# A change to a kernel

A Trainium2 kernel in raw Bass. Each change is traced through the code before it is run; then its result is given, and at the end why.

## The inputs

From the reference program:

~~~python
kernel_name = 'mk_perceiver_d1_seqx_r2_8ba40d'
~~~

The reference program's inputs, by name, type and shape:

~~~text
x: float32 [1, 256, 512]
ctx_1024: float32 [1, 25088, 512]
L0_xattn_w_q: float32 [512, 512]
L0_xattn_w_k: float32 [512, 512]
L0_xattn_w_v: float32 [512, 512]
L0_xattn_w_o: float32 [512, 512]
L0_attn_Wq_down: float32 [512, 1024]
L0_attn_Wk_down: float32 [512, 1024]
L0_attn_Wv_down: float32 [512, 1024]
L0_attn_Wq_up_c: float32 [64, 16]
L0_attn_Wq_up_e: float32 [64, 16]
L0_attn_Wk_up_c: float32 [64, 16]
L0_attn_Wk_up_e: float32 [64, 16]
L0_attn_Wv_up: float32 [64, 32]
L0_attn_Wc: float32 [512, 512]
L0_ffn_clip_x: float32 [1]
L0_ffn_clip_down: float32 [1]
L0_ffn_w_gate: float32 [1408, 512]
L0_ffn_w_up: float32 [1408, 512]
L0_ffn_w_down: float32 [512, 1408]
~~~

## The kernel

This version passes the check below. Parts that the changes do not touch are left out, as marked.

~~~python
from contextlib import ExitStack
import concourse.bass as bass
from concourse import mybir
F32 = mybir.dt.float32
F32R = mybir.dt.float32r
BF16 = mybir.dt.bfloat16
ALU = mybir.AluOpType
ACT = mybir.ActivationFunctionType
AX = mybir.AxisListType
P = 128
D = 512
T = 256
H = 16
DH = D // H
C = D // P
QT = T // P
BK = 512
KT = BK // P
HG = H // C
HP = 2 * HG
STEPS = HP * QT
ROWS = 3 * DH
L = 64
I = 1408
IT = I // P
HIDDEN_PARTS = ((0, 3), (3, 7), (7, IT))
QMAX = 127.0
ROUND = 1.5 * 2 ** 23
EPS = 1e-5
WEIGHT_STEPS = 7
FAR = 3.0e38
def need(engine, semaphore, value):
    if not isinstance(value, int) or value > 0:
        engine.wait_ge(semaphore, value)
def perceiver_layer(nc, x, ctx, wq, wk, wv, wo, wq_down, wk_down, wv_down, wq_up_c, wq_up_e, wk_up_c, wk_up_e,
                    wv_up, wc, clip_x, clip_down, w_gate_up, w_down, identity, cos, sin, mask, turned_dram,
                    rows_dram, inverse_dram, integers_dram, scales_dram, out):
    NB = ctx.shape[0]
    HALVES = 2 * NB
    ROUNDS = (2, (HALVES - 3) // 4)
    LAST = HALVES + 2
    with ExitStack() as stack:
        def sem(name):
            return stack.enter_context(nc.semaphore(name))
        def psum(name):
            return stack.enter_context(nc.psum_tensor(name, [P, 2, 512], F32))
        place = [(nc.sbuf_base + 31) // 32 * 32]
        def sb(name, shape, dtype, at=None):
            size = 1
            for n in shape[1:]:
                size *= n
            size = (size * (2 if dtype == BF16 else 4) + 31) // 32 * 32
            if at is None:
                at = place[0]
                place[0] += size
            return nc.alloc_sbuf_tensor_at(name, shape, dtype, offset=at)
        ident = sb("ident", [P, P], F32)
        small = sb("small", [P, 128], F32)
# ... lines 59 to 100 left out
        spot = [wk_at]
        def over(name, shape, dtype=F32, at=None):
            size = 4 if dtype == F32 else 2
            for n in shape[1:]:
                size *= n
            if at is None:
                at = spot[0]
                spot[0] += size
            return sb(name, shape, dtype, at=at)
        wo_sb = over("wo_sb", [P, C, D])
        down_at = spot[0]
        v_down_at = probs_at + 6 * C * I
        down_sb = [over("down_sb0", [P, C, H * L]), over("down_sb1", [P, C, H * L]),
                   over("down_sb2", [P, C, H * L], at=v_down_at)]
        gate_t = over("gate_t", [P, C, I], BF16)
        wc_sb = over("wc_sb", [P, C, D])
        up_sb = [over(f"up_sb{i}", [P, 2 * DH]) for i in range(3)]
        turn_sb = [over(f"turn_sb{i}", [P, 2 * DH]) for i in range(2)]
        cos_sb = over("cos_sb", [P, T])
        sin_sb = over("sin_sb", [P, T])
        mask_sb = over("mask_sb", [P, QT, T])
        ident_bf = over("ident_bf", [P, P], BF16)
        assert spot[0] <= k_hi_at
        spot[0] = k_hi_at
        x1 = over("x1", [P, QT, D])
        rot_plain = over("rot_plain", [P, C, T])
        rot_turned = over("rot_turned", [P, C, T], at=spot[0])
        normed1 = over("normed1", [P, QT, D])
        normed1_t = over("normed1_t", [P, C, T])
        silu = over("silu", [P, IT, T], at=spot[0])
        hidden = over("hidden", [P, IT, T], at=spot[0] + 4 * IT * T)
        latent = [over(f"latent{i}", [P, H // 2, T]) for i in range(3)]
        assert 8 * IT * T <= 12 * (H // 2) * T and spot[0] <= probs_at
        q_masked = over("q_masked", [P, HG, C, T], at=down_at)
        spot[0] = down_at + 16384
        y_t = over("y_t", [P, C, T])
        masked = [over(f"masked{i}", [P, QT, T]) for i in range(2)]
        att = [over(f"att{i}", [P, QT, T]) for i in range(2)]
        att_t = [over(f"att_t{i}", [P, QT, T]) for i in range(2)]
        k_t = over("k_t", [P, C, T], at=o_acc_at)
        v_nat = over("v_nat", [P, QT, D], at=o_acc_at + 4096)
        spot[0] = probs_at
        down_raw = over("down_raw", [P, C, I])
        down_q = over("down_q", [P, C, I], BF16)
        spot[0] = v_down_at + 4 * C * H * L
        assert spot[0] >= k_stack_at + 4 * H * BK
# ... lines 147 to 157 left out
        ps_proj = psum("ps_proj")
        ps_tile = psum("ps_tile")
        ps_unit = psum("ps_unit")
        ps_out = psum("ps_out")
# ... lines 162 to 226 left out
        blocks_turned = sem("blocks_turned")
        attended_projected = sem("attended_projected")
        x1_made = sem("x1_made")
        normed1_made = sem("normed1_made")
        normed1_turned = sem("normed1_turned")
        normed1_t_made = sem("normed1_t_made")
        latent_projected = sem("latent_projected")
        latent_made = sem("latent_made")
        q_masked_zeroed = sem("q_masked_zeroed")
        up_projected = sem("up_projected")
        rotated = sem("rotated")
        v_up_projected = sem("v_up_projected")
        v_nat_made = sem("v_nat_made")
        head_scored = sem("head_scored")
        head_masked = sem("head_masked")
        head_maxed = sem("head_maxed")
        head_exped = sem("head_exped")
        head_inverted = sem("head_inverted")
        head_normed = sem("head_normed")
        head_turned = sem("head_turned")
        head_t_made = sem("head_t_made")
        att_t_zeroed = sem("att_t_zeroed")
        head_used = sem("head_used")
        y_made = sem("y_made")
# ... lines 251 to 277 left out
        def halves(engine, body):
            for h in range(4 * ROUNDS[0]):
                body(h, h % 4, h // 4)
            with engine.Fori(*ROUNDS) as m:
                for r in range(4):
                    body(4 * m + r, r, m)
            for h in range(4 * ROUNDS[1], LAST + 1):
                body(h, h % 4, h // 4)
# ... lines 286 to 288 left out
        def turn_groups():
            groups = []
            for turn in turns:
                last = groups[-1] if groups else []
                if last and len(last) < 8 and last[0][1] is turn[1] and last[0][3] == turn[3]:
                    last.append(turn)
                else:
                    groups.append([turn])
            return groups
        TURNS = len(turn_groups())
        GATE_TURNS = sum(group[0][0] is gate_q for group in turn_groups())
        EARLY_TURNS = 3 * GATE_TURNS // 2
        def gate_turn(h, s):
            n = STEPS * (h - HALVES - 1) + s - STEPS // 2 if isinstance(h, int) else -1
            return n // 3 if n >= 0 and n % 3 == 0 and n // 3 < GATE_TURNS else None
        def turn_source(n):
            return turn_banks[n % 2][:, 0:P * len(turn_groups()[n])]
        def turn_target(n):
            _, dst, t, c = turn_groups()[n][0]
            return dst[:, c, P * t:P * (t + len(turn_groups()[n]))]
        def latent_banks(i):
            return (ps_unit, ps_out) if i == 1 else (ps_proj, ps_tile)
        def head_bank(h):
            return (ps_proj, ps_tile)[h % 4 // 2][:, h % 2, :]
        def head_stats(h, what, t):
            at = 32 + 8 * (h % 2) + 2 * what + t
            return small[:, at:at + 1]
        def hidden_bank(it):
            return (ps_proj, ps_tile)[it % 4 // 2]
        def weight_round(m):
            return not isinstance(m, int) or 1 <= m <= 2 * IT
        def in_range(h, first, last):
            return not isinstance(h, int) or first <= h <= last
        def stacked_count(r, m, back):
            return 3 * HG // 2 * 16 * (m + (r - back) // 4 + 1)
        @block.sync
        def _(sync):
            sync.dma_start(tokens[:], x).then_inc(tokens_landed, 16)
            sync.dma_start(ident[:], identity).then_inc(tokens_landed, 16)
            sync.dma_start(wk_raw[:], wk).then_inc(wk_landed, 16)
            sync.dma_start(ctx_raw[:], ctx[0]).then_inc(ctx_landed, 16)
# ... lines 330 to 333 left out
            for r, part in enumerate((q_hi, q_lo, q_hi)):
                for j in range(HG):
                    sync.dma_start(q_stack[DH * r:DH * (r + 1), j::HG, :].bitcast(F32),
                                   part[DH * j:DH * (j + 1), :, :].bitcast(F32)).then_inc(q_stacked, 16)
            def spread_row(rows, chunk, landed):
                sync.dma_start(
                    alpha_cols[:, chunk, :],
                    bass.AP(tensor=rows.tensor, offset=chunk * HG * T, ap=[[T, HG], [0, DH], [1, T]])
                ).then_inc(landed, 16)
            def half(h, r, m):
# ... lines 344 to 375 left out
                if in_range(h, 0, HALVES - 1):
                    need(sync, unit_scored, STEPS * (h - 3))
                    sync.wait_ge(k_hi_made, 2 * h + 2)
                    for row, part in ((0, k_hi), (1, k_hi), (2, k_lo)):
                        if row == 2:
                            sync.wait_ge(k_lo_made, 2 * h + 2)
                        for j in range(HG):
                            sync.dma_start(
                                k_stack[r // 2][DH * row:DH * (row + 1), HP * eta + j:HP * (eta + 1):HG, :]
                                .bitcast(F32), part[DH * j:DH * (j + 1), :, :].bitcast(F32)).then_inc(k_stacked[j // 2][r], 16)
                if in_range(h, 2, HALVES + 1):
                    done = h - 2
# ... lines 388 to 425 left out
            sync.dma_start(scales_dram.rearrange("c p -> p c"), small[:, 86:86 + C],
                           allow_slow_non_contiguous=True).then_inc(down_scales_stored, 16)
            sync.wait_ge(down_scales_stored, 16)
            sync.dma_start(down_scale_row[:], scales_dram.rearrange("c p -> (c p)").partition_broadcast(P)
# ... lines 430 to 436 left out
        def _(pool):
            nc.gpsimd.memset(o_acc[:], 0.0).then_inc(zeroed, 1)
            pool.wait_ge(zeroed, 1)
            nc.gpsimd.memset(k_stack[0][ROWS:ROWS + 2, :, :].bitcast(F32), 1.0).then_inc(ones_made, 1)
            def split_low(blk, parity, c):
                pool.wait_ge(ctx_hi_made, C * blk + c + 1)
                need(pool, v_projected, KT * (blk - 1))
                nc.gpsimd.tensor_tensor(ctx_lo[parity][:, c, :], ctx_raw[:, c, :],
                                        ctx_hi[parity][:, c, :].bitcast(F32), ALU.subtract
                                        ).then_inc(ctx_lo_made, 1)
            pool.wait_ge(ones_made, 1)
            for c in range(C):
                split_low(0, 0, c)
            pool.wait_ge(w_lo_made, 2)
            pool.wait_ge(q_projected, 1)
            pool.wait_ge(ctx_lo_made, C)
            nc.gpsimd.memset(k_stack[1][ROWS:ROWS + 2, :, :].bitcast(F32), 1.0).then_inc(ones_made, 1)
            pool.wait_ge(ones_made, 2)
            def half(h, r, m):
                for a in range(2):
                    if in_range(h, 3, LAST):
                        group = 2 * (h - 3) + a
                        chunk = 2 * ((r + 1) % 2) + a
                        pool.wait_ge(alpha_landed[(r + 1) % 2], 32 * (2 * m + (r - 3) // 2 + 1))
                        need(pool, out_added, group - 3)
                        if isinstance(h, int) and h == 3 and a == 0:
                            pool.wait_ge(zeroed, 1)
                        nc.gpsimd.tensor_tensor(o_acc[:, chunk, :], o_acc[:, chunk, :],
                                                alpha_cols[:, chunk, :], ALU.mult).then_inc(out_scaled, 1)
                if r % 2 == 1 and in_range(h, 1, HALVES - 3):
                    for c in range(C):
                        split_low(2 * m + r // 2 + 1, (r // 2 + 1) % 2, c)
            halves(pool, half)
            for i in range(2):
                pool.wait_ge(row_amax_made, i + 1)
                nc.gpsimd.partition_all_reduce(small[:, 22 + i:23 + i], small[:, 20 + i:21 + i], P,
                                               bass.bass_isa.ReduceOp.max).then_inc(amax_made, 1)
        @block.scalar
        def _(act):
            act.wait_ge(root_asked, 1)
            nc.scalar.activation(small[:, 4:6], small[:, 2:4], ACT.Sqrt).then_inc(root_taken, 1)
            def half(h, r, m):
                if r == 3 and weight_round(m):
                    act.wait_ge(weight_steps, WEIGHT_STEPS * m)
                    nc.scalar.dma_start(integers_dram[m - 1], weight_int[:]).then_inc(weight_stored, 16)
                for s in range(STEPS):
                    if in_range(h, 3, LAST):
                        unit = STEPS * (h - 3) + s
                        pair = (STEPS // 2) * (h - 3) + s // 2
                        act.wait_ge(unit_scored, unit + 1)
                        need(act, pair_used, pair - 3)
                        nc.scalar.activation(probs[:, (s // 2) % KT, s % 2, :], ps_unit[:, s % 2, :],
                                             ACT.Exp).then_inc(unit_exped, 1)
                    if in_range(h, 1, HALVES):
                        tile = STEPS * (h - 1) + s
                        eta = (r - 1) % 2
                        act.wait_ge(tile_maxed, tile + 1)
                        if s == 0:
                            need(act, sums_updated, h - 2)
# ... lines 496 to 498 left out
                    if s == 1 and in_range(h, 2, HALVES + 1):
                        act.wait_ge(diffs_made, h - 1)
                        need(act, stats_turned, h - 2)
                        need(act, sums_scaled, 2 * (h - 2))
                        nc.scalar.activation(stats[:, 4:6, :], diffs[:], ACT.Exp).then_inc(diffs_exped, 1)
            halves(act, half)
            def move_turns(first, last):
                for n in range(first, last):
                    act.wait_ge(ffn_turned, n + 1)
                    nc.scalar.copy(turn_target(GATE_TURNS + n), turn_source(GATE_TURNS + n)
                                   ).then_inc(ffn_t_made, 1)
            move_turns(0, 1)
            act.wait_ge(root_asked, 2)
            nc.scalar.activation(small[:, 4:6], small[:, 2:4], ACT.Sqrt).then_inc(root_taken, 1)
            move_turns(1, EARLY_TURNS - GATE_TURNS)
            for i in range(3):
                for j, bank in enumerate(latent_banks(i)):
                    act.wait_ge(latent_projected, 2 * i + j + 1)
                    nc.scalar.copy(latent[i][:, 4 * j:4 * j + 4, :].rearrange("p c t -> p (c t)"),
                                   bank[:].rearrange("p b n -> p (b n)")).then_inc(latent_made, 1)
            act.wait_ge(clip_asked, 1)
            nc.scalar.activation(small[:, 18:20], small[:, 16:18], ACT.Exp, scale=-1.0).then_inc(clip_exped, 1)
            act.wait_ge(v_up_projected, 1)
            nc.scalar.copy(v_nat[:], ps_out[:]).then_inc(v_nat_made, 1)
            for h in range(H + 1):
                if h < H:
                    for t in range(QT):
                        act.wait_ge(head_maxed, h + 1)
                        need(act, head_turned, h - 1)
                        nc.scalar.activation(att[h % 2][:, t, :], masked[h % 2][:, t, :], ACT.Exp,
                                             bias=head_stats(h, 0, t), accum_out=head_stats(h, 1, t)
                                             ).then_inc(head_exped, 1)
                if h > 0:
                    act.wait_ge(head_turned, h)
                    need(act, head_used, h - 2)
                    b = (h - 1) % 2
                    nc.scalar.copy(att_t[b][:, 0, :], ps_unit[:, b, 0:T]).then_inc(head_t_made, 1)
                    nc.scalar.copy(att_t[b][:, 1, P:T], ps_unit[:, b, T:T + P]).then_inc(head_t_made, 1)
            move_turns(EARLY_TURNS - GATE_TURNS, EARLY_TURNS - GATE_TURNS + 3)
            act.wait_ge(root_asked, 3)
            nc.scalar.activation(small[:, 4:6], small[:, 2:4], ACT.Sqrt).then_inc(root_taken, 1)
            move_turns(EARLY_TURNS - GATE_TURNS + 3, TURNS - GATE_TURNS)
            act.wait_ge(scales_made, 1)
            for it in range(IT):
                act.wait_ge(ffn_up_projected, it + 1)
                nc.scalar.activation(silu[:, it, :], hidden_bank(it)[:, it % 2, 0:T], ACT.Silu,
                                     scale=small[:, 64 + it:65 + it]).then_inc(silu_made, 1)
        @block.vector
        def _(dve):
            steps = [0]
            def own(instruction):
                steps[0] += 1
                instruction.then_inc(chain, 1)
                dve.wait_ge(chain, steps[0])
            def split_high(blk, parity, c):
                dve.wait_ge(ctx_landed, 16 * (blk + 1))
                need(dve, v_projected, KT * (blk - 1))
                nc.vector.tensor_copy(ctx_hi[parity][:, c, :], ctx_raw[:, c, :]).then_inc(ctx_hi_made, 1)
            def own_all(instructions):
                for instruction in instructions:
                    steps[0] += 1
                    instruction.then_inc(chain, 1)
                dve.wait_ge(chain, steps[0])
            def layer_norm(source, result, count, add=None):
                variance, root, new = small[:, 2:4], small[:, 4:6], small[:, 6:8]
                parts, moments = small[:, 110:122], small[:, 122:126]
# ... lines 565 to 570 left out
                own_all([nc.vector.bn_aggr(moments[:, 2 * t:2 * (t + 1)], parts[:, 6 * t:6 * (t + 1)])
                         for t in range(QT)])
                nc.vector.tensor_scalar(variance, moments[:, 1:4:2], EPS, None, ALU.add).then_inc(root_asked, 1)
                dve.wait_ge(root_taken, count)
                own(nc.vector.reciprocal(new, root))
# ... lines 576 to 588 left out
            for raw, landed, hi, lo, i in ((wk_raw, wk_landed, wk_hi, wk_lo, 0),
# ... lines 590 to 595 left out
                if i == 0:
# ... lines 597 to 599 left out
                    nc.vector.tensor_copy(normed_t[:].rearrange("p c t -> p (c t)"),
                                          ps_unit[:].rearrange("p b n -> p (b n)")).then_inc(normed_t_made, 1)
            dve.wait_ge(q_projected, 1)
            nc.vector.tensor_scalar(q_nat[:].rearrange("p c t -> p (c t)"),
# ... lines 604 to 610 left out
            def move_y(chunk):
                dve.wait_ge(head_used, HG * (chunk + 1))
                nc.vector.tensor_copy(y_t[:, chunk, :], ps_out[:, chunk % 2, 0:T]).then_inc(y_made, 1)
            def to_integers(result, scratch, values, inverse):
                own(nc.vector.tensor_scalar(scratch, values, inverse, QMAX, ALU.mult, ALU.min))
                own(nc.vector.tensor_scalar(scratch, scratch, -QMAX - 1.0, ROUND, ALU.max, ALU.add))
                own(nc.vector.tensor_scalar(result, scratch, ROUND, None, ALU.subtract))
            def quantise_rows(raw, result, tiles, at, done):
                scale = small[:, at:at + tiles]
                own(nc.vector.tensor_reduce(scale, raw[:], AX.X, ALU.max, apply_absolute_value=True))
                own(nc.vector.tensor_scalar(scale, scale, 1.0 / QMAX, None, ALU.mult))
                own(nc.vector.reciprocal(small[:, 100:100 + tiles], scale))
                for t in range(tiles):
                    own(nc.vector.tensor_scalar(raw[:, t, :], raw[:, t, :], small[:, 100 + t:101 + t], QMAX,
                                                ALU.mult, ALU.min))
                own(nc.vector.tensor_scalar(raw[:], raw[:], -QMAX - 1.0, ROUND, ALU.max, ALU.add))
                own(nc.vector.tensor_scalar(result[:], raw[:], ROUND, None, ALU.subtract))
                nc.vector.engine_nop().then_inc(done, 1)
            def scale_of(i):
                dve.wait_ge(amax_made, i + 1)
                scale = small[:, 24 + i:25 + i]
                own(nc.vector.tensor_tensor(scale, small[:, 18 + i:19 + i], small[:, 22 + i:23 + i], ALU.mult))
                own(nc.vector.tensor_scalar(scale, scale, 1.0 / QMAX, None, ALU.mult))
                own(nc.vector.reciprocal(small[:, 26 + i:27 + i], scale))
            def k_high(h, r, m, a):
                dve.wait_ge(k_projected, 2 * h + a + 1)
                for late in range(2):
                    need(dve, k_stacked[late][(r - 1) % 4], stacked_count(r, m, 1))
                nc.vector.tensor_copy(k_hi[:, a, :], ps_proj[:, a, :]).then_inc(k_hi_made, 1)
            def k_low(h, a):
                dve.wait_ge(k_hi_made, 2 * h + a + 1)
                nc.vector.tensor_tensor(k_lo[:, a, :], ps_proj[:, a, :], k_hi[:, a, :].bitcast(F32),
                                        ALU.subtract).then_inc(k_lo_made, 1)
            def v_copy(h, r, m, a):
                dve.wait_ge(v_projected, 2 * h + a + 1)
                need(dve, pair_used, STEPS * (2 * m + r // 2 - 1))
                nc.vector.tensor_copy(v_sb[r // 2 % 2][:, 2 * (r % 2) + a, :], ps_proj[:, a, :]
                                      ).then_inc(v_made, 1)
            def add_out(group, chunk):
                dve.wait_ge(pair_used, KT * (group + 1))
                dve.wait_ge(out_scaled, group + 1)
                nc.vector.tensor_tensor(o_acc[:, chunk, :], o_acc[:, chunk, :],
                                        ps_out[:, chunk % 2, 0:T], ALU.add).then_inc(out_added, 1)
            def half(h, r, m):
                eta = r % 2
                done = h - 2
                now, before = (r // 2 + 1) % 2, r // 2
                for s in range(STEPS):
                    if in_range(h, 1, HALVES):
                        tile = STEPS * (h - 1) + s
                        dve.wait_ge(tile_scored, tile + 1)
                        nc.vector.tensor_reduce(block_neg_max[:, (r - 1) % 2, s:s + 1], ps_tile[:, s % 2, :],
                                                AX.X, ALU.max, negate=True).then_inc(tile_maxed, 1)
                    if s in (4, 8) and in_range(h, 0, HALVES - 1):
                        k_high(h, r, m, s // 4 - 1)
# ... lines 666 to 695 left out
                    if s == 6 and in_range(h, 2, HALVES + 1):
                        dve.wait_ge(tile_summed, STEPS * (h - 1))
                        need(dve, sums_updated, done)
                        nc.vector.tensor_tensor(sum_parts[:, 0, :], row_sum[:, eta, :], stats[:, 4, :],
                                                ALU.mult).then_inc(sums_scaled, 1)
                        nc.vector.tensor_tensor(sum_parts[:, 1, :], block_sum[:, eta, :], stats[:, 5, :],
                                                ALU.mult).then_inc(sums_scaled, 1)
                        dve.wait_ge(sums_scaled, 2 * (done + 1))
                        nc.vector.tensor_tensor(row_sum[:, eta, :], sum_parts[:, 0, :], sum_parts[:, 1, :],
                                                ALU.add).then_inc(sums_updated, 1)
                    if s == 8 and isinstance(h, int) and h == HALVES + 1:
                        dve.wait_ge(sums_updated, HALVES)
# ... lines 708 to 711 left out
                    if s == 2 and isinstance(h, int) and h == HALVES + 1:
                        dve.wait_ge(v_projected, 2 * HALVES)
                        own_all([nc.vector.memset(w[:], 0.0) for w in up_sb + turn_sb])
                        nc.vector.engine_nop().then_inc(blocks_zeroed, 1)
                        nc.vector.tensor_copy(ident_bf[:], ident[:]).then_inc(ident_bf_made, 1)
                    n = gate_turn(h, s - 1)
                    if n is not None:
# ... lines 719 to 751 left out
            dve.wait_ge(out_added, 2 * HALVES)
            nc.vector.tensor_tensor(o_acc[:], o_acc[:], alpha_cols[:], ALU.mult).then_inc(out_divided, 1)
            def residual(projected):
                def add(t):
                    dve.wait_ge(projected, t + 1)
                    own(nc.vector.tensor_tensor(x1[:, t, :], x1[:, t, :], ps_proj[:, t, :], ALU.add))
                return add
            dve.wait_ge(x_again, 16)
            layer_norm(x1, normed1, 2, residual(attended_projected))
            nc.vector.engine_nop().then_inc(normed1_made, 1)
            dve.wait_ge(normed1_turned, 1)
            nc.vector.tensor_copy(normed1_t[:].rearrange("p c t -> p (c t)"),
                                  ps_unit[:].rearrange("p b n -> p (b n)")).then_inc(normed1_t_made, 1)
            dve.wait_ge(attn_landed, 16 * 16)
            for w, turned in zip(up_sb, turn_sb):
                for k in range(2):
                    rows, e = slice(L * k, L * (k + 1)), DH * k + DH // 2
                    own(nc.vector.tensor_scalar(turned[rows, e:e + DH // 2:2], w[rows, e + 1:e + DH // 2:2], -1.0,
                                                None, ALU.mult))
                    own(nc.vector.tensor_copy(turned[rows, e + 1:e + DH // 2:2], w[rows, e:e + DH // 2:2]))
            nc.vector.engine_nop().then_inc(blocks_turned, 1)
            dve.wait_ge(ffn_landed, 16 * 3)
            quantise_rows(down_raw, down_q, C, 86, down_quantised)
            nc.vector.engine_nop().then_inc(clip_asked, 1)
            dve.wait_ge(clip_exped, 1)
            own(nc.vector.tensor_scalar(small[:, 18:20], small[:, 18:20], 1.0, None, ALU.add))
            own(nc.vector.reciprocal(small[:, 18:20], small[:, 18:20]))
            dve.wait_ge(latent_projected, 2)
            own(nc.vector.memset(q_masked[:], 0.0))
            dve.wait_ge(latent_projected, 4)
            for b in range(2):
                own(nc.vector.memset(att_t[b][:, 1, 0:P], 0.0))
            for i, scale in ((0, DH ** -0.5), (1, 1.0)):
                plain, turned = (ps_unit, ps_out) if i == 0 else (ps_proj, ps_tile)
                dve.wait_ge(up_projected, i + 1)
                for c in range(C):
                    nc.vector.scalar_tensor_tensor(rot_plain[:, c, :], plain[:, c // 2, T * (c % 2):T * (c % 2 + 1)],
                                                   scale, cos_sb[:], ALU.mult, ALU.mult)
                for c in range(C):
                    last = nc.vector.scalar_tensor_tensor(rot_turned[:, c, :],
                                                          turned[:, c // 2, T * (c % 2):T * (c % 2 + 1)],
                                                          scale, sin_sb[:], ALU.mult, ALU.mult)
                own(last)
                if i == 0:
                    for j in range(HG):
                        rows = slice(DH * j, DH * (j + 1))
                        last = nc.vector.tensor_tensor(q_masked[rows, j, :, :], rot_plain[rows, :, :],
                                                       rot_turned[rows, :, :], ALU.add)
                    last.then_inc(rotated, 1)
                    dve.wait_ge(rotated, 1)
                else:
                    nc.vector.tensor_tensor(k_t[:], rot_plain[:], rot_turned[:], ALU.add).then_inc(rotated, 1)
            for h in range(H + 1):
                if h < H:
                    b = h % 2
                    dve.wait_ge(head_scored, h + 1)
                    need(dve, head_exped, 2 * (h - 1))
                    nc.vector.tensor_tensor(masked[b][:].rearrange("p t k -> p (t k)"), head_bank(h),
                                            mask_sb[:].rearrange("p t k -> p (t k)"), ALU.add
                                            ).then_inc(head_masked, 1)
                    dve.wait_ge(head_masked, h + 1)
                    nc.vector.tensor_reduce(small[:, 32 + 8 * b:34 + 8 * b], masked[b][:], AX.X, ALU.max,
                                            negate=True).then_inc(head_maxed, 1)
                if h > 0:
                    b = (h - 1) % 2
                    dve.wait_ge(head_exped, 2 * h)
                    nc.vector.reciprocal(small[:, 36 + 8 * b:38 + 8 * b], small[:, 34 + 8 * b:36 + 8 * b]
                                         ).then_inc(head_inverted, 1)
                    dve.wait_ge(head_inverted, h)
                    for t in range(QT):
                        nc.vector.tensor_scalar(att[b][:, t, 0:P * (t + 1)], att[b][:, t, 0:P * (t + 1)],
                                                head_stats(h - 1, 2, t), None, ALU.mult).then_inc(head_normed, 1)
                if h % HG == 2 and h > HG:
                    move_y(h // HG - 1)
            move_y(C - 1)
            layer_norm(x1, normed1, 3, residual(y_projected))
            nc.vector.engine_nop().then_inc(normed2_made, 1)
            nc.vector.tensor_reduce(small[:, 20:21], normed1[:], AX.XY, ALU.max, apply_absolute_value=True
                                    ).then_inc(row_amax_made, 1)
            scale_of(0)
            nc.vector.tensor_scalar(small[:, 64:64 + 2 * IT], weight_scales[:], small[:, 24:25], None, ALU.mult
                                    ).then_inc(scales_made, 1)
            dve.wait_ge(scales_made, 1)
# ... lines 835 to 847 left out
            dve.wait_ge(hidden_maxed, IT)
            nc.vector.tensor_reduce(small[:, 21:22], small[:, 94:94 + IT], AX.X, ALU.max).then_inc(row_amax_made, 1)
            scale_of(1)
            for first, last in HIDDEN_PARTS:
# ... lines 852 to 855 left out
            for t in range(QT):
                dve.wait_ge(ffn_down_projected, t + 1)
                own(nc.vector.scalar_tensor_tensor(y2[:, t, :], ps_out[:, t, :], small[:, 25:26], down_scale_row[:],
                                                   ALU.mult, ALU.mult))
                nc.vector.tensor_tensor(x1[:, t, :], x1[:, t, :], y2[:, t, :], ALU.add).then_inc(result_made, 1)
        @block.tensor
        def _(pe):
# ... lines 863 to 879 left out
            SPLIT = (0, 4, 8, 11, 12)
# ... lines 881 to 917 left out
            def turn_group(n, done):
                for k, (src, _, t, c) in enumerate(turn_groups()[n]):
                    last = nc.tensor.transpose(turn_banks[n % 2][:, P * k:P * (k + 1)],
                                               src[:, t, P * c:P * (c + 1)], ident_bf[:])
                last.then_inc(done, 1)
# ... lines 923 to 990 left out
            def turn_weights(first, last):
                for n in range(first - GATE_TURNS, last - GATE_TURNS):
                    need(pe, ffn_t_made, n - 1)
                    turn_group(n + GATE_TURNS, ffn_turned)
# ... lines 995 to 1004 left out
            def turn_rows(rows, done):
                for c in range(C):
                    for t in range(QT):
                        last = nc.tensor.transpose(
                            ps_unit[:, c // 2, T * (c % 2) + P * t:T * (c % 2) + P * (t + 1)],
                            rows[:, t, P * c:P * (c + 1)], ident[:])
                last.then_inc(done, 1)
# ... lines 1012 to 1016 left out
            for i in range(3):
                for b, banks in enumerate(latent_banks(i)):
# ... lines 1019 to 1021 left out
                    for lc in range(4):
                        for c in range(C):
                            at = P * (4 * b + lc)
                            last = nc.tensor.matmul(banks[:, lc // 2, T * (lc % 2):T * (lc % 2 + 1)],
                                                    down_sb[i][:, c, at:at + P], normed1_t[:, c, :],
                                                    start=(c == 0), stop=(c == C - 1))
                    last.then_inc(latent_projected, 1)
            pe.wait_ge(blocks_turned, 1)
            for i in range(2):
                pe.wait_ge(latent_made, (4, 6)[i])
                for w, banks in ((up_sb[i], latent_banks(1 - i)[0]), (turn_sb[i], latent_banks(1 - i)[1])):
                    for hp in range(H // 2):
                        c, k = hp // 2, hp % 2
                        last = nc.tensor.matmul(banks[2 * DH * k:2 * DH * (k + 1), c // 2, T * (c % 2):T * (c % 2 + 1)],
                                                w[:], latent[i][:, hp, :], start=True, stop=True)
                last.then_inc(up_projected, 1)
            pe.wait_ge(rotated, 1)
            for t in range(QT):
                for hp in range(H // 2):
                    last = nc.tensor.matmul(ps_out[:, t, 2 * DH * hp:2 * DH * (hp + 1)],
                                            latent[2][:, hp, P * t:P * (t + 1)], up_sb[2][:],
                                            start=True, stop=True)
            last.then_inc(v_up_projected, 1)
            def head_scores(h):
                c, j = h // HG, h % HG
                need(pe, head_masked, h - 3)
                for t in range(QT):
                    last = nc.tensor.matmul(head_bank(h)[:, T * t:T * (t + 1)],
                                            q_masked[:, j, c, P * t:P * (t + 1)], k_t[:, c, :],
                                            start=True, stop=True)
                last.then_inc(head_scored, 1)
            def head_turns(h):
                pe.wait_ge(head_normed, 2 * (h + 1))
                need(pe, head_t_made, 2 * (h - 1))
                for n, (kt, t) in enumerate(((0, 0), (0, 1), (1, 1))):
                    last = nc.tensor.transpose(ps_unit[:, h % 2, P * n:P * (n + 1)],
                                               att[h % 2][:, t, P * kt:P * (kt + 1)], ident[:])
                last.then_inc(head_turned, 1)
            def head_output(h):
                c, j = h // HG, h % HG
                pe.wait_ge(head_t_made, 2 * (h + 1))
                if j == 0:
                    need(pe, y_made, c - 1)
                for kt in range(QT):
                    last = nc.tensor.matmul(ps_out[DH * j:DH * (j + 1), c % 2, 0:T],
                                            v_nat[:, kt, DH * h:DH * (h + 1)], att_t[h % 2][:, kt, :],
                                            start=(kt == 0), stop=(kt == QT - 1))
                last.then_inc(head_used, 1)
            pe.wait_ge(rotated, 2)
            pe.wait_ge(v_nat_made, 1)
            for h in range(H + 3):
                if h < H:
                    head_scores(h)
                if 2 <= h < H + 2:
                    head_turns(h - 2)
                if h >= 3:
                    head_output(h - 3)
            pe.wait_ge(y_made, C)
            for t in range(QT):
                for c in range(C):
                    last = nc.tensor.matmul(ps_proj[:, t, :], y_t[:, c, P * t:P * (t + 1)], wc_sb[:, c, :],
                                            start=(c == 0), stop=(c == C - 1))
                last.then_inc(y_projected, 1)
            pe.wait_ge(down_quantised, 1)
            pe.wait_ge(head_masked, H)
            turn_weights(EARLY_TURNS, TURNS - 3)
            pe.wait_ge(normed2_made, 1)
            turn_rows(normed1, x_turned)
            turn_weights(TURNS - 3, TURNS)
            pe.wait_ge(x_q_made, 1)
            pe.wait_ge(ffn_t_made, TURNS - GATE_TURNS)
            for it in range(IT):
                need(pe, hidden_made, it - 3)
                for k, w in enumerate((gate_t, up_t)):
                    for c in range(C):
                        last = nc.tensor.matmul(hidden_bank(it)[:, it % 2, T * k:T * (k + 1)],
                                                w[:, c, P * it:P * (it + 1)], x_q[:, c, :],
                                                start=(c == 0), stop=(c == C - 1))
# ... lines 1100 to 1108 left out
def rope_tables():
    import numpy as np
    inv = (1.0 / np.float32(10000.0) ** (np.arange(0, DH // 2, 2, dtype=np.float32) / np.float32(DH // 2))).astype(np.float32)
    angle = (np.arange(T, dtype=np.float32)[:, None] * inv[None, :]).astype(np.float32)
    angle = np.concatenate((angle, angle), axis=1).T
    cos = np.concatenate((np.ones((DH // 2, T), np.float32), np.cos(angle)))
    sin = np.concatenate((np.zeros((DH // 2, T), np.float32), np.sin(angle)))
    return np.tile(cos, (HG, 1)).astype(np.float32), np.tile(sin, (HG, 1)).astype(np.float32)
def kernel(**inputs):
    import numpy as np
    import concourse.bacc as bacc
    from concourse.bass_utils import run_bass_kernel_spmd
    def a(name):
        return np.asarray(inputs[name])
    def chunked(w):
        return np.ascontiguousarray(w.reshape(-1, P, w.shape[1]).transpose(1, 0, 2))
    token = np.arange(T)
    causal = np.where(token[None, :] <= token[:, None], 0.0, -FAR).astype(np.float32)
    cos, sin = rope_tables()
    arrays = {
        "x": chunked(a("x")[0]),
        "ctx": np.ascontiguousarray(a("ctx_1024")[0].reshape(-1, BK, C, P).transpose(0, 3, 2, 1)),
        "wq": chunked(a("L0_xattn_w_q").T), "wk": chunked(a("L0_xattn_w_k").T),
        "wv": chunked(a("L0_xattn_w_v").T), "wo": chunked(a("L0_xattn_w_o").T),
        "wq_down": chunked(a("L0_attn_Wq_down")), "wk_down": chunked(a("L0_attn_Wk_down")),
        "wv_down": chunked(a("L0_attn_Wv_down")),
        "wq_up_c": a("L0_attn_Wq_up_c"), "wq_up_e": a("L0_attn_Wq_up_e"),
        "wk_up_c": a("L0_attn_Wk_up_c"), "wk_up_e": a("L0_attn_Wk_up_e"),
        "wv_up": a("L0_attn_Wv_up"), "wc": chunked(a("L0_attn_Wc")),
        "clip_x": a("L0_ffn_clip_x"), "clip_down": a("L0_ffn_clip_down"),
        "w_gate_up": np.concatenate((a("L0_ffn_w_gate"), a("L0_ffn_w_up"))).reshape(2 * IT, P, D),
        "w_down": chunked(a("L0_ffn_w_down")),
        "identity": np.eye(P, dtype=np.float32), "cos": cos, "sin": sin, "mask": chunked(causal),
    }
    nc = bacc.Bacc("TRN2", target_bir_lowering=False, num_devices=1)
    aps = {n: nc.dram_tensor(f"in_{n}", v.shape, F32, kind="ExternalInput").ap() for n, v in arrays.items()}
    turned = nc.dram_tensor("turned_stats", (P, 6 * STEPS), F32, kind="Internal").ap()
    rows = nc.dram_tensor("rows", (H, T), F32, kind="Internal").ap()
    inverse = nc.dram_tensor("inverse_sums", (H, T), F32, kind="Internal").ap()
    integers = nc.dram_tensor("integer_weights", (2 * IT, P, D), BF16, kind="Internal").ap()
    scales = nc.dram_tensor("down_scales", (C, P), F32, kind="Internal").ap()
    out = nc.dram_tensor("out_0", (P, QT, D), F32, kind="ExternalOutput").ap()
# ... lines 1151 to 1154 left out
    got = result.results[0]["out_0"].reshape(P, QT, D)
    return np.ascontiguousarray(got.transpose(1, 0, 2)).reshape(1, T, D)
~~~

## The check

Each version is built for the chip and then run in the instruction-level simulator with its race detector on. The run must end, and the outputs must be finite and agree with the reference within bounds. A version can fail by a data race, a semaphore race, a deadlock, NaN or inf, wrong values, a read of memory that it has not written, or a refusal by the build. The simulator fills memory that was never written with NaN and refuses most reads of bytes that still belong to an earlier tile.

## Change 1, to the kernel above

~~~diff
--- before.py
+++ after.py
@@ -118,7 +118,8 @@
         turn_sb = [over(f"turn_sb{i}", [P, 2 * DH]) for i in range(2)]
         cos_sb = over("cos_sb", [P, T])
         sin_sb = over("sin_sb", [P, T])
-        mask_sb = over("mask_sb", [P, QT, T])
+        mask_sb = over("mask_sb", [P, P])
+        mask_bf = over("mask_bf", [P, P], BF16)
         ident_bf = over("ident_bf", [P, P], BF16)
         assert spot[0] <= k_hi_at
         spot[0] = k_hi_at
@@ -134,7 +135,6 @@
         q_masked = over("q_masked", [P, HG, C, T], at=down_at)
         spot[0] = down_at + 16384
         y_t = over("y_t", [P, C, T])
-        masked = [over(f"masked{i}", [P, QT, T]) for i in range(2)]
         att = [over(f"att{i}", [P, QT, T]) for i in range(2)]
         att_t = [over(f"att_t{i}", [P, QT, T]) for i in range(2)]
         k_t = over("k_t", [P, C, T], at=o_acc_at)
@@ -233,12 +233,13 @@
         latent_projected = sem("latent_projected")
         latent_made = sem("latent_made")
         q_masked_zeroed = sem("q_masked_zeroed")
+        q_plain_read = sem("q_plain_read")
+        mask_made = sem("mask_made")
         up_projected = sem("up_projected")
         rotated = sem("rotated")
         v_up_projected = sem("v_up_projected")
         v_nat_made = sem("v_nat_made")
         head_scored = sem("head_scored")
-        head_masked = sem("head_masked")
         head_maxed = sem("head_maxed")
         head_exped = sem("head_exped")
         head_inverted = sem("head_inverted")
@@ -310,6 +311,8 @@
             return (ps_unit, ps_out) if i == 1 else (ps_proj, ps_tile)
         def head_bank(h):
             return (ps_proj, ps_tile)[h % 4 // 2][:, h % 2, :]
+        def head_tile(h, t):
+            return head_bank(h)[:, P * t:P * (2 * t + 1)]
         def head_stats(h, what, t):
             at = 32 + 8 * (h % 2) + 2 * what + t
             return small[:, at:at + 1]
@@ -467,6 +470,9 @@
                     for c in range(C):
                         split_low(2 * m + r // 2 + 1, (r // 2 + 1) % 2, c)
             halves(pool, half)
+            pool.wait_ge(latent_projected, 2)
+            nc.gpsimd.memset(q_masked[:], 0.0).then_inc(q_masked_zeroed, 1)
+            pool.wait_ge(q_masked_zeroed, 1)
             for i in range(2):
                 pool.wait_ge(row_amax_made, i + 1)
                 nc.gpsimd.partition_all_reduce(small[:, 22 + i:23 + i], small[:, 20 + i:21 + i], P,
@@ -519,13 +525,13 @@
             act.wait_ge(clip_asked, 1)
             nc.scalar.activation(small[:, 18:20], small[:, 16:18], ACT.Exp, scale=-1.0).then_inc(clip_exped, 1)
             act.wait_ge(v_up_projected, 1)
-            nc.scalar.copy(v_nat[:], ps_out[:]).then_inc(v_nat_made, 1)
+            nc.scalar.copy(v_nat[:], ps_unit[:]).then_inc(v_nat_made, 1)
             for h in range(H + 1):
                 if h < H:
                     for t in range(QT):
-                        act.wait_ge(head_maxed, h + 1)
+                        act.wait_ge(head_maxed, 2 * (h + 1))
                         need(act, head_turned, h - 1)
-                        nc.scalar.activation(att[h % 2][:, t, :], masked[h % 2][:, t, :], ACT.Exp,
+                        nc.scalar.activation(att[h % 2][:, t, 0:P * (t + 1)], head_tile(h, t), ACT.Exp,
                                              bias=head_stats(h, 0, t), accum_out=head_stats(h, 1, t)
                                              ).then_inc(head_exped, 1)
                 if h > 0:
@@ -770,14 +776,13 @@
                                                 None, ALU.mult))
                     own(nc.vector.tensor_copy(turned[rows, e + 1:e + DH // 2:2], w[rows, e:e + DH // 2:2]))
             nc.vector.engine_nop().then_inc(blocks_turned, 1)
+            nc.vector.tensor_copy(mask_bf[:], mask_sb[:]).then_inc(mask_made, 1)
             dve.wait_ge(ffn_landed, 16 * 3)
             quantise_rows(down_raw, down_q, C, 86, down_quantised)
             nc.vector.engine_nop().then_inc(clip_asked, 1)
             dve.wait_ge(clip_exped, 1)
             own(nc.vector.tensor_scalar(small[:, 18:20], small[:, 18:20], 1.0, None, ALU.add))
             own(nc.vector.reciprocal(small[:, 18:20], small[:, 18:20]))
-            dve.wait_ge(latent_projected, 2)
-            own(nc.vector.memset(q_masked[:], 0.0))
             dve.wait_ge(latent_projected, 4)
             for b in range(2):
                 own(nc.vector.memset(att_t[b][:, 1, 0:P], 0.0))
@@ -785,14 +790,18 @@
                 plain, turned = (ps_unit, ps_out) if i == 0 else (ps_proj, ps_tile)
                 dve.wait_ge(up_projected, i + 1)
                 for c in range(C):
-                    nc.vector.scalar_tensor_tensor(rot_plain[:, c, :], plain[:, c // 2, T * (c % 2):T * (c % 2 + 1)],
-                                                   scale, cos_sb[:], ALU.mult, ALU.mult)
+                    last = nc.vector.scalar_tensor_tensor(rot_plain[:, c, :],
+                                                          plain[:, c // 2, T * (c % 2):T * (c % 2 + 1)],
+                                                          scale, cos_sb[:], ALU.mult, ALU.mult)
+                if i == 0:
+                    last.then_inc(q_plain_read, 1)
                 for c in range(C):
                     last = nc.vector.scalar_tensor_tensor(rot_turned[:, c, :],
                                                           turned[:, c // 2, T * (c % 2):T * (c % 2 + 1)],
                                                           scale, sin_sb[:], ALU.mult, ALU.mult)
                 own(last)
                 if i == 0:
+                    dve.wait_ge(q_masked_zeroed, 1)
                     for j in range(HG):
                         rows = slice(DH * j, DH * (j + 1))
                         last = nc.vector.tensor_tensor(q_masked[rows, j, :, :], rot_plain[rows, :, :],
@@ -806,12 +815,9 @@
                     b = h % 2
                     dve.wait_ge(head_scored, h + 1)
                     need(dve, head_exped, 2 * (h - 1))
-                    nc.vector.tensor_tensor(masked[b][:].rearrange("p t k -> p (t k)"), head_bank(h),
-                                            mask_sb[:].rearrange("p t k -> p (t k)"), ALU.add
-                                            ).then_inc(head_masked, 1)
-                    dve.wait_ge(head_masked, h + 1)
-                    nc.vector.tensor_reduce(small[:, 32 + 8 * b:34 + 8 * b], masked[b][:], AX.X, ALU.max,
-                                            negate=True).then_inc(head_maxed, 1)
+                    for t in range(QT):
+                        nc.vector.tensor_reduce(head_stats(h, 0, t), head_tile(h, t), AX.X, ALU.max,
+                                                negate=True).then_inc(head_maxed, 1)
                 if h > 0:
                     b = (h - 1) % 2
                     dve.wait_ge(head_exped, 2 * h)
@@ -1035,20 +1041,21 @@
                         last = nc.tensor.matmul(banks[2 * DH * k:2 * DH * (k + 1), c // 2, T * (c % 2):T * (c % 2 + 1)],
                                                 w[:], latent[i][:, hp, :], start=True, stop=True)
                 last.then_inc(up_projected, 1)
-            pe.wait_ge(rotated, 1)
+            pe.wait_ge(q_plain_read, 1)
             for t in range(QT):
                 for hp in range(H // 2):
-                    last = nc.tensor.matmul(ps_out[:, t, 2 * DH * hp:2 * DH * (hp + 1)],
+                    last = nc.tensor.matmul(ps_unit[:, t, 2 * DH * hp:2 * DH * (hp + 1)],
                                             latent[2][:, hp, P * t:P * (t + 1)], up_sb[2][:],
                                             start=True, stop=True)
             last.then_inc(v_up_projected, 1)
             def head_scores(h):
                 c, j = h // HG, h % HG
-                need(pe, head_masked, h - 3)
+                need(pe, head_exped, 2 * (h - 3))
                 for t in range(QT):
-                    last = nc.tensor.matmul(head_bank(h)[:, T * t:T * (t + 1)],
-                                            q_masked[:, j, c, P * t:P * (t + 1)], k_t[:, c, :],
-                                            start=True, stop=True)
+                    nc.tensor.matmul(head_tile(h, t), q_masked[:, j, c, P * t:P * (t + 1)],
+                                     k_t[:, c, 0:P * (t + 1)], start=True, stop=False)
+                    last = nc.tensor.matmul(head_bank(h)[:, 2 * P * t:2 * P * t + P], ident_bf[:], mask_bf[:],
+                                            start=False, stop=True)
                 last.then_inc(head_scored, 1)
             def head_turns(h):
                 pe.wait_ge(head_normed, 2 * (h + 1))
@@ -1068,10 +1075,12 @@
                                             start=(kt == 0), stop=(kt == QT - 1))
                 last.then_inc(head_used, 1)
             pe.wait_ge(rotated, 2)
-            pe.wait_ge(v_nat_made, 1)
+            pe.wait_ge(mask_made, 1)
             for h in range(H + 3):
                 if h < H:
                     head_scores(h)
+                if h == 2:
+                    pe.wait_ge(v_nat_made, 1)
                 if 2 <= h < H + 2:
                     head_turns(h - 2)
                 if h >= 3:
@@ -1083,7 +1092,7 @@
                                             start=(c == 0), stop=(c == C - 1))
                 last.then_inc(y_projected, 1)
             pe.wait_ge(down_quantised, 1)
-            pe.wait_ge(head_masked, H)
+            pe.wait_ge(head_exped, 2 * H)
             turn_weights(EARLY_TURNS, TURNS - 3)
             pe.wait_ge(normed2_made, 1)
             turn_rows(normed1, x_turned)
@@ -1123,7 +1132,7 @@
     def chunked(w):
         return np.ascontiguousarray(w.reshape(-1, P, w.shape[1]).transpose(1, 0, 2))
     token = np.arange(T)
-    causal = np.where(token[None, :] <= token[:, None], 0.0, -FAR).astype(np.float32)
+    causal = np.where(token[None, :P] <= token[:P, None], 0.0, -FAR).astype(np.float32)
     cos, sin = rope_tables()
     arrays = {
         "x": chunked(a("x")[0]),
@@ -1138,7 +1147,7 @@
         "clip_x": a("L0_ffn_clip_x"), "clip_down": a("L0_ffn_clip_down"),
         "w_gate_up": np.concatenate((a("L0_ffn_w_gate"), a("L0_ffn_w_up"))).reshape(2 * IT, P, D),
         "w_down": chunked(a("L0_ffn_w_down")),
-        "identity": np.eye(P, dtype=np.float32), "cos": cos, "sin": sin, "mask": chunked(causal),
+        "identity": np.eye(P, dtype=np.float32), "cos": cos, "sin": sin, "mask": causal,
     }
     nc = bacc.Bacc("TRN2", target_bir_lowering=False, num_devices=1)
     aps = {n: nc.dram_tensor(f"in_{n}", v.shape, F32, kind="ExternalInput").ap() for n, v in arrays.items()}
~~~

### Trace

1. The hunks, in order.
- `mask_sb` shrinks to [128,128] fp32; new `mask_bf` [128,128] bf16; `ident_bf` moves.
- `masked` removed; `att`, `att_t` move down 4096 bytes.
- Semaphores `q_plain_read`, `mask_made` added, `head_masked` removed.
- `head_tile(h,t)`: columns P·t to P·(2t+1) of the head's bank.
- GpSimd takes the `q_masked` memset and increments `q_masked_zeroed`.
- ScalarE copies `v_nat` from `ps_unit`; Exp reads `head_tile`, waits `head_maxed` 2(h+1).
- VectorE makes `mask_bf`, drops the `q_masked` memset, increments `q_plain_read`, waits `q_masked_zeroed`, reduces from PSUM per t.
- TensorE: v-up goes to `ps_unit` after `q_plain_read`; scores gain a mask matmul; `v_nat_made` wait moves to h == 2; final wait becomes `head_exped` 32.
- Host mask becomes [128,128].

2. Layout. Mask bytes per partition go from 2048 to 512 + 256, so `ident_bf` sits 1280 bytes lower, still within the area over `wk_at`. Its writer follows `dve.wait_ge(v_projected, 2 * HALVES)`, the same wait that guards the `up_sb` memsets in that area. The mask DMA is left out; `attn_landed` 16·16 is unchanged and both sides are now [128,128]. `mask_bf` is written after `dve.wait_ge(attn_landed, 16 * 16)` and read after `pe.wait_ge(mask_made, 1)`. −3.0e38 is below bf16's largest magnitude, about 3.39e38, so it stays finite.

3. Does the moved `att`/`att_t` overlap live data? With offsets from `down_at`: `down_sb0` is 4·1024·4 = 16384 bytes, `down_sb1` 16384 to 32768. `y_t` 16384–20480, `att` now 20480–24576, `att_t` 24576–28672. All inside `down_sb1`, read last by the i = 1 latent matmuls, which bring `latent_projected` to 4. The `att_t` memset follows `dve.wait_ge(latent_projected, 4)`; `att` writes follow `head_maxed`, later on VectorE. The overlap is ordered.

4. GpSimd memset. `q_masked` is 4·4·256·4 = 16384 bytes, exactly `down_sb0`. The i = 0 matmuls give `latent_projected` 1 and 2; `pool.wait_ge(latent_projected, 2)` follows them. VectorE writes rows only after `dve.wait_ge(q_masked_zeroed, 1)`. TensorE reads follow `rotated` 2. The target is SBUF, legal for GpSimd. No cycle: `latent_projected` 2 needs nothing from GpSimd after its `halves`.

5. v-up into `ps_unit`. Earlier users: the latent i = 1 copy, done before `pe.wait_ge(latent_made, 4)`; the q up matmuls (`latent_banks(1)[0]` = `ps_unit`); VectorE's four `rot_plain` reads, c = 0..3 over both banks. The increment is on the c = 3 read; the Trainium skill, PSUM — Partial Sum Buffer, states the VectorE queue is strict FIFO, and the passing increments on a `last` instruction rest on the same. `pe.wait_ge(q_plain_read, 1)` closes the overwrite. `latent[2]` is covered by `latent_made` 6. ScalarE then reads `ps_unit` after `v_up_projected`; `head_turns(0)` writes `ps_unit` at loop h = 2, right after `pe.wait_ge(v_nat_made, 1)`. `head_output(0)` at h = 3 reads `v_nat` later still. `ps_out` is next written by `head_output(0)`, after `rotated` 2, which follows VectorE's `rot_turned` reads.

6. Same-engine order on VectorE after the dropped `own(memset)`. The `own` memsets of `att_t` and `own(last)` remain. `rot_plain` is read after `own(last)` of the later `rot_turned` group, as before.

7. Score shapes. t = 0: tile columns 0–128, keys 0–128, mask onto columns 0–128. t = 1: tile columns 128–384, keys 0–256, mask onto 256–384, which are keys 128–256, the diagonal block. `ident_bf.T @ mask_bf` = mask[q, k], 0 for k ≤ q. Both operands bf16.

8. Written-bits. The PSUM page states a `first_mm` matmul clears bits, not data, over the bank. Order: start t0 (sets 0–128), mask adds on 0–128, start t1 clears the bank and sets 128–384, mask adds on 256–384. The t0 group is finished before the clear, and its data stays. Each mask matmul lands where bits are set. A masked score is about −3e38, finite; Exp gives 0; each row keeps its diagonal, so the max is finite.

9. Unwritten `att`. Exp now writes `att[:, 0, 0:128]` and `att[:, 1, 0:256]`. Normalising reads `0:P*(t+1)`; transposes read (kt,t) = (0,0), (0,1), (1,1). Columns 128–256 at t = 0 are never read. Sums cover the same unmasked keys.

10. Bank sharing between engines. Banks by h % 4: `ps_proj` 0, 1, `ps_tile` 0, 1. VectorE reads after `head_scored` h+1, incremented after both tiles. ScalarE waits `head_maxed` 2(h+1): h = 0 → 2, h = 15 → 32, so both reduces on that bank are complete before either Exp. VectorE on bank h+1 meanwhile is another bank. Rewrite: h = 3 needs 0, fresh bank; h = 4 needs `head_exped` 2, both Exps of head 0; h = 9 needs 12, heads 0–5, reusing head 5's bank; h = 15 needs 24, heads 0–11, reusing head 11's. First use of the banks follows `rotated` 2, after VectorE read k's projection.

11. Stats slot. Reduce of h writes slot h % 2 after `need(dve, head_exped, 2 * (h - 1))`, which is head h−2's bias reads. The sum column of head h−2 is read by the reciprocal in VectorE trip h−1; ScalarE overwrites it after `head_maxed` 2(h+1), from trip h. The removed `dve.wait_ge(head_masked, h + 1)` guarded only `masked`; trip h−1 also waits `head_inverted` h−1, so the read is complete.

12. `y_projected` matmuls write `ps_proj` after `y_made` 4. `move_y(3)` waits `head_used` 16, which follows `head_t_made` 32, `head_turned` 16, `head_normed` 32, `head_exped` 32. All PSUM reads of scores are done. `head_exped` reaches 32, so the final wait is met.

13. Deadlock? TensorE scores h = 0..2 need nothing from ScalarE. ScalarE copies `v_nat` before its head loop. `head_scores(4)` needs Exp of head 0, which needs only `head_scored` 1. Exp h needs `head_turned` h−1, issued at TensorE trip h; `head_scores(h+1)` needs only Exps to h−3. `head_scores(h)` at trip h needs Exps through h−4, whose turns were issued by trip h−4. No cycle.

14. Weighing. No fault is found on the printed lines. The riskiest new accesses are the v-up overwrite of `ps_unit`, closed by `pe.wait_ge(q_plain_read, 1)` and `pe.wait_ge(v_nat_made, 1)`, and two engines reading one score bank, closed by `act.wait_ge(head_maxed, 2 * (h + 1))`. The left-out mask DMA is the remaining unknown. The version is expected to pass.

Verdict before the run: it passes the check (chance of passing: 80 in 100).

### Result

The version passed the check.

## Why change 1 passed

A near version failed with a data race:

~~~text
PsumBankConflict: PSUM bank conflict (core 0): Activation READ(ps_proj) and the earlier DVE READ(ps_proj) both use PSUM bank 0, partitions 0-31, and nothing orders them: the earlier instruction is DVE instruction #3690 and engine Activation is only synchronized with DVE instructions through #3689.
Prior Instruction I-5109 : DVE TensorReduce out=[dt.float32@small_50_set+33:[[128, 128], [1, 1]]] in=[dt.float32@ps_proj_set+128:[[1024, 128], [1, 256]]] op=AluOpType.max axis=AxisListType.X negate=True  update:S[head_maxed]++1
[cut]
~~~

From that version to this one:

~~~diff
--- before.py
+++ after.py
@@ -530,5 +530,5 @@
                 if h < H:
                     for t in range(QT):
-                        act.wait_ge(head_maxed, 2 * h + t + 1)
+                        act.wait_ge(head_maxed, 2 * (h + 1))
                         need(act, head_turned, h - 1)
                         nc.scalar.activation(att[h % 2][:, t, 0:P * (t + 1)], head_tile(h, t), ACT.Exp,
~~~

The weakest place is the score bank. `head_tile(h, 0)` (columns 0 to 128) and `head_tile(h, 1)` (columns 128 to 384) share one bank, and both VectorE (`tensor_reduce`) and ScalarE (Exp) read it; before the change ScalarE read `masked` in SBUF.

The deciding rule: two engines may not use the same bank and quadrant unordered, reads against reads and disjoint columns included. It comes from the Trainium skill, PSUM — Partial Sum Buffer, and the message agrees.

`act.wait_ge(head_maxed, 2 * (h + 1))` keeps it: `head_maxed` rises once per reduce, so both reduces of head h are complete before either Exp.

The near version waited for `2 * h + t + 1`. At t = 0 that covers only the t = 0 reduce. The message names I-5109, the reduce of `ps_proj` from offset 128 over 256 columns in bank 0, which is `head_tile(h, 1)`, likely of head 0, against an Activation read synchronized only through #3689, one short of #3690. That read is the t = 0 Exp: its wait is met by the t = 0 reduce, which the code issues just before the t = 1 reduce.

On the chip (not run), that page reports a collision error and wrong read data for such an overlap; the simulator pass settles nothing about the chip.

The trace in hindsight. Step 10 decided it: both tiles share a bank, and `head_maxed` 2(h+1) holds ScalarE until both reduces finish.

Step 13 is right in "Exp h needs `head_turned` h−1, issued at TensorE trip h": a count of h−1 means `head_turns(h - 2)`, issued at trip h by `2 <= h < H + 2`; its loose phrase "whose turns were issued by trip h−4" is right only for the turns those Exps wait on; the turns of head h−4 itself come at trip h−2. The no-cycle finding stands.

Step 2 rested on left-out lines (the mask DMA, the extent of the `wk_at` area). The pass settles these in the simulator only.

To carry over. When a change makes two engines read tiles of one PSUM bank and quadrant directly, count the wait per bank and quadrant, not per tile: the second engine must wait until every earlier access of the first engine to that bank and quadrant is complete, even for reads of disjoint columns.
